# A change to a kernel

A Trainium2 kernel in raw Bass. Each change is traced through the code before it is run; then its result is given, and at the end why.

## The inputs

From the reference program:

~~~python
kernel_name = 'mk_seq_preln_d1_jaxref_r4_c9e25c'
_drawn_inputs = setup_inputs
def setup_inputs(seed: int=0):
    np.random.seed(seed)
    _w = jnp.asarray
    def _L0_attn_setup():
        import jax, jax.numpy as jnp
        import numpy as np
        B, S, D, H, R = (2, 512, 256, 16, 64)
        HD = D // H
        VOCAB = 2 * R + 1
        key = jax.random.key(seed)
        ks = jax.random.split(key, 7)
        s = 0.02
        return {'x': jax.random.normal(ks[0], (B, S, D), jnp.float32), 'W_qkv': jax.random.normal(ks[1], (D, 3 * D), jnp.float32) * s, 'b_qkv': jnp.zeros((3 * D,), jnp.float32), 'W_out': jax.random.normal(ks[2], (D, D), jnp.float32) * s, 'b_out': jnp.zeros((D,), jnp.float32), 'rel_emb_k': jax.random.normal(ks[3], (VOCAB, HD), jnp.float32) * s, 'rel_emb_v': jax.random.normal(ks[4], (VOCAB, HD), jnp.float32) * s}
    _L0_attn_in = _L0_attn_setup()
    def _L0_ffn_setup():
        import jax, jax.numpy as jnp
        import numpy as np
        BLOCK = 16
        _GRID = jnp.array([0.0, 0.5, 1.0, 1.5, 2.0, 3.0, 4.0, 6.0], dtype=jnp.float32)
        _MID = jnp.array([0.25, 0.75, 1.25, 1.75, 2.5, 3.5, 5.0], dtype=jnp.float32)
        def fp4_quant_dequant(x):
            shape = x.shape
            xb = x.reshape(shape[:-1] + (shape[-1] // BLOCK, BLOCK))
            scale = jnp.max(jnp.abs(xb), axis=-1, keepdims=True) / 6.0
            scale = jnp.maximum(scale, jnp.float32(1e-12))
            xn = xb / scale
            idx = jnp.searchsorted(_MID, jnp.abs(xn))
            q = _GRID[idx] * jnp.sign(xn) * scale
            return q.reshape(shape)
        def fp4_linear(x, w):
            xq = fp4_quant_dequant(x)
            wq = fp4_quant_dequant(w)
            return jnp.einsum('bsk,nk->bsn', xq, wq)
        key = jax.random.key(seed)
        k1, k2, k3, k4 = jax.random.split(key, 4)
        H, I = (256, 704)
        x = jax.random.normal(k1, (4, 1024, H), dtype=jnp.float32)
        w_gate = jax.random.normal(k2, (I, H), dtype=jnp.float32) * 0.02
        w_up = jax.random.normal(k3, (I, H), dtype=jnp.float32) * 0.02
        w_down = jax.random.normal(k4, (H, I), dtype=jnp.float32) * 0.02
        return {'x': x, 'w_gate': w_gate, 'w_up': w_up, 'w_down': w_down}
    _L0_ffn_in = _L0_ffn_setup()
    _d = {'L0_attn_x': _L0_attn_in['x'], 'L0_attn_W_qkv': _L0_attn_in['W_qkv'], 'L0_attn_b_qkv': _L0_attn_in['b_qkv'], 'L0_attn_W_out': _L0_attn_in['W_out'], 'L0_attn_b_out': _L0_attn_in['b_out'], 'L0_attn_rel_emb_k': _L0_attn_in['rel_emb_k'], 'L0_attn_rel_emb_v': _L0_attn_in['rel_emb_v'], 'L0_ffn_w_gate': _L0_ffn_in['w_gate'], 'L0_ffn_w_up': _L0_ffn_in['w_up'], 'L0_ffn_w_down': _L0_ffn_in['w_down']}
    _x0 = _d['L0_attn_x']
    _d['L0_attn_x'] = jax.random.normal(jax.random.fold_in(jax.random.key(seed), 1), (2, 2048, 256), dtype=_x0.dtype)
    del _x0
    return _d
def setup_inputs(seed=0):
    import zlib
    import numpy as np
    out = dict(_drawn_inputs(seed))
    spreads = {'L0_attn_b_qkv': (0.0, 0.1), 'L0_attn_b_out': (0.0, 0.1)}
    factors = {'L0_attn_W_qkv': 8.0, 'L0_attn_rel_emb_k': 8.0, 'L0_attn_rel_emb_v': 8.0}
    for name, (base, spread) in spreads.items():
        noise = np.random.default_rng([zlib.crc32(name.encode()), seed]).standard_normal(out[name].shape)
        drawn = base * np.exp(spread * noise) if base else spread * noise
        out[name] = jnp.asarray(drawn.astype(out[name].dtype))
    for name, factor in factors.items():
        out[name] = (out[name] * factor).astype(out[name].dtype)
    return out
~~~

## The kernel

This version passes the check below. Parts that the changes do not touch are left out, as marked.

~~~python
from contextlib import ExitStack
import numpy as np
import concourse.bass as bass
from concourse import mybir
F32, BF16, I32 = mybir.dt.float32, mybir.dt.bfloat16, mybir.dt.int32
ALU = mybir.AluOpType
ACT = mybir.ActivationFunctionType
AX = mybir.AxisListType
P = 128
B, S, D, H, R = 2, 2048, 256, 16, 64
HD = D // H
FFN = 704
QBLK = 16
HG = 4
NG = H // HG
GRP = B * NG
NQ = 512
QB = S // NQ
CH = NQ // P
KT = S // P
HALF = P // 2
EPS = 1e-5
PART_Q = (0, 0, 1, 0, 2, 1)
PART_K = (0, 1, 0, 2, 0, 1)
# ... lines 25 to 35 left out
def semaphores(nc, ctx, names):
    out = []
    for n in names.split():
        n, _, k = n.partition("*")
        out.append([ctx.enter_context(nc.semaphore(f"{n}{i}")) for i in range(int(k))] if k
                   else ctx.enter_context(nc.semaphore(n)))
    return out
def wait_alone(eng, passed, sem, value):
    eng.wait_ge(sem, value)
    eng.sem_inc(passed, 1)
class Chain:
    def __init__(self, eng, sem, base=0):
        self.eng, self.sem, self.base, self.n = eng, sem, base, 0
# ... lines 49 to 53 left out
    def link(self, ins):
        self.mark(ins)
        self.hold()
def constants(nc, c, rel_k, rel_v, b_qkv, F_d, skew):
    with ExitStack() as ctx:
        (k_masks, k_dma, k_toe, k_dve, k_rel, k_parts, k_pool, k_zero, k_pad, k_f) = semaphores(
# ... lines 60 to 69 left out
        vd = ctx.enter_context(nc.sbuf_tensor("rv_diff", [P, 2, HD], F32))
        zeros = ctx.enter_context(nc.sbuf_tensor("zeros", [P, H, P], F32))
        block = ctx.enter_context(nc.Block())
        last = 2 * R
        @block.gpsimd
        def _(pool):
            g = nc.gpsimd
            g.memset(c.ident[:], 0.0).then_inc(k_pool, 1)
# ... lines 78 to 92 stand in the diff
        def _(sp):
            with nc.allow_non_contiguous_dma("small tables, once"):
                sp.dma_start(relT[:], rel_k.rearrange("r d -> d r")).then_inc(k_dma, 16)
                sp.dma_start(bcol[:], b_qkv.rearrange("(t p) -> p t", p=P)).then_inc(k_dma, 16)
                for g in range(8):
                    sp.dma_start(relc[16 * g:16 * g + 16, :], rel_k[0:last + 1:last, :].rearrange("r d -> d r")).then_inc(k_dma, 16)
            sp.dma_start(bv[:], b_qkv[None, 2 * D:3 * D].broadcast_to([P, D])).then_inc(k_dma, 16)
            sp.dma_start(rv[:, 0, :], rel_v[0:1, :].broadcast_to([P, HD])).then_inc(k_dma, 16)
            sp.dma_start(rv[:, 1, :], rel_v[last:last + 1, :].broadcast_to([P, HD])).then_inc(k_dma, 16)
            sp.dma_start(rvt[:], rel_v[1:last + 1, :]).then_inc(k_dma, 16)
# ... lines 103 to 121 stand in the diff
            v = nc.vector
            ch = Chain(dve, k_dve)
            dve.wait_ge(k_dma, 16 * 14)
            ch.mark(v.tensor_sub(vd[:, 0, :], rvt[:], rv[:, 0, :]))
            ch.link(v.tensor_sub(vd[:, 1, :], rvt[:], rv[:, 1, :]))
            dve.sem_inc(k_rel, 1)
            ch.mark(v.memset(diff[:, DREL - 1:DREL], 0.0))
            ch.mark(v.tensor_sub(diff[:, 0:P], relT[:, 1:P + 1], relT[:, 0:1].broadcast_to([HD, P])))
            ch.link(v.tensor_sub(diff[:, P:DREL - 1], relT[:, 1:P], relT[:, last:last + 1].broadcast_to([HD, P - 1])))
            ch.link(v.tensor_copy(prt[:, 0, :], diff[:]))
            ch.link(v.tensor_sub(res[:, 0, :], diff[:], prt[:, 0, :]))
            ch.link(v.tensor_copy(prt[:, 1, :], res[:, 0, :]))
            ch.link(v.tensor_sub(res[:, 1, :], res[:, 0, :], prt[:, 1, :]))
            ch.link(v.tensor_copy(prt[:, 2, :], res[:, 1, :]))
            dve.sem_inc(k_parts, 1)
            qb, kb = bcol[:, 0:2], bcol[:, 2:4]
            lo, hi = relc[:, 0:1].broadcast_to([P, 2]), relc[:, 1:2].broadcast_to([P, 2])
            ch.link(v.tensor_scalar(c.bias[:, 0, :], qb, 0.25, None, ALU.mult))
            ch.link(v.tensor_add(c.bias[:, 1, :], kb, hi))
            ch.link(v.tensor_add(c.bias[:, 2, :], kb, lo))
            ch.link(v.memset(c.bias[:, 3, :], 0.0))
            bvh = bv[:].rearrange("p (h d) -> p h d", h=H)
            def wide(x):
# ... lines 145 to 154 stand in the diff
    for j in range(NBLK):
        n0 = len(sets)
        for ft in range(2):
            sets.append(("q", ft, 3, j * NQ))
# ... lines 159 to 174 left out
    with ExitStack() as ctx:
        def sb(name, shape, dt=F32):
            return ctx.enter_context(nc.sbuf_tensor(name, shape, dt))
# ... lines 178 to 194 left out
        raw = sb("raw", [P, 4, NQ])
# ... lines 196 to 199 left out
        block = ctx.enter_context(nc.Block())
        rows = {"q": dr.q_parts, "far": dr.k_far}
        TURN_AFTER = 4
        def blocks(eng, step):
# ... lines 204 to 211 left out
        def _(pool):
            with pool.Fori(0, B) as b:
                for j in range(NBLK):
                    pool.wait_ge(ln_done, b * NBLK + j + 1)
                    pool.dma_start(xt[:, j % 2], x[b, j * NQ:(j + 1) * NQ, :].rearrange("(i p) d -> p i d", p=P)).then_inc(x_in[j % 2], 16)
        @block.sync
        def _(sp):
            sp.dma_start(w[:], w_qkv.rearrange("(c p) n -> p c n", p=P)).then_inc(w_in, 16)
            with sp.Fori(0, B) as b:
                for j in range(NBLK):
                    for m in of_block[j]:
                        kind, ft, _, c0 = sets[m]
                        wait_alone(sp, passed, p3_ready, b * NS + m + 1)
                        sp.dma_start(rows[kind][:, bass.ds(b * D + ft * P, P), c0:c0 + NQ].rearrange("t r c -> r t c"),
                                     parts[:, m % SLOTS]).then_inc(set_out[m % SLOTS], 16)
                    for m in v_of[j]:
                        _, _, r0 = vops[m]
                        wait_alone(sp, passed, v_added, b * NV + m + 2)
                        sp.dma_start(dr.v_far[bass.ds(b * NG, NG), r0:r0 + P, :].rearrange("g p c -> p g c"),
                                     vs[:, m % VSLOTS].rearrange("p (g h) c -> p g (h c)", g=NG)).then_inc(v_out[m % VSLOTS], 16)
            for i in range(SLOTS):
                wait_alone(sp, passed, set_out[i], 16 * (B * NS // SLOTS + 1))
            for i in range(VSLOTS):
                wait_alone(sp, passed, v_out[i], 16 * (B * NV // VSLOTS + 1))
# ... lines 236 to 279 left out
        def _(dve):
# ... lines 281 to 310 left out
            def values(b, m, n):
                i, bi, _ = vops[m]
# ... lines 313 to 316 left out
            def step(b, j, more):
# ... lines 318 to 321 left out
                for m in ms:
                    kind, ft, bi, _ = sets[m]
# ... lines 324 to 337 left out
        def _(pe):
# ... lines 339 to 348 left out
            def step(b, j, more):
# ... lines 350 to 353 left out
                for bank in range(4):
                    col = (0 if bank < 2 else D) + (bank % 2) * P
# ... lines 356 to 374 left out
class Dram:
    def __init__(self, nc):
        def d(name, shape, dt=F32):
            return nc.dram_tensor(name, shape, dt).ap()
# ... lines 379 to 385 stand in the diff
    def __init__(self, nc, ctx):
        def sb(name, shape, dt=F32):
            return ctx.enter_context(nc.sbuf_tensor(name, shape, dt))
        self.ident = sb("ident", [P, P])
# ... lines 390 to 397 stand in the diff
EDGES = {0: (0, slice(0, HALF), slice(HALF, P), 0), QB - 1: (1, slice(HALF, P), slice(0, HALF), CH - 1)}
MIXED = [
    [(0, True, 1, 3), (2, True, 3, 1)],
# ... lines 401 to 408 left out
APER = 4
APAIRS = HG * CH
ROUND = APAIRS * APER
# ... lines 412 to 423 stand in the diff
AHEAD = sum(RATE[ASTEPS:])
assert sum(RATE) == ROUND
def place(n, ends=False):
# ... lines 427 to 430 left out
    return it * SEQ + RUNITS
def attention(nc, c, dr):
    with ExitStack() as ctx:
# ... lines 434 to 447 stand in the diff
        keys = sb("keys", [NRS, 2, HG, KW], BF16)
        qs = sb("queries", [NRS, QB, HG, NQ], BF16)
        rel = sb("rel_scores", [P, APAIRS, DREL])
        near = sb("rel_near", [P, APAIRS, 2, P])
        vals = sb("vals", [P, 2, VT, HG, 32])
        probs = sb("probs", [P, 4, 2, NQ])
        band = sb("band_probs", [P, 2, HG, CH, P])
        relp = sb("rel_products", [P, 2, NQ])
# ... lines 456 to 464 left out
        psS = ctx.enter_context(nc.psum_tensor("psS", [P, 4, NQ], F32))
        psA = ctx.enter_context(nc.psum_tensor("psA", [P, 2, NQ], F32))
        psC = ctx.enter_context(nc.psum_tensor("psC", [P, NQ], F32))
        psM = ctx.enter_context(nc.psum_tensor("psM", [P, NQ], F32))
        block = ctx.enter_context(nc.Block())
        KDMAS, VDMAS = 6, 2
        def group_rows(g):
            return bass.ds(g * HG * HD, HG * HD)
        def edges_before(it, g, qb):
# ... lines 474 to 481 stand in the diff
                for r, p in enumerate(PART_Q):
                    sp.dma_start(qs[16 * r:16 * r + 16, qb], dr.q_parts[p, group_rows(g), qb * NQ:(qb + 1) * NQ]
                                 .rearrange("(h d) c -> d h c", h=HG)).then_inc(q_in[qb], 16)
# ... lines 485 to 489 left out
            def turn_diagonals(m, turned):
                wait_alone(sp, passed, unit_done, turned)
                sp.dma_start(skew_rows(dr.skew)[:, :, 0:DREL], rel[:]).then_inc(skew_out, 16)
                wait_alone(sp, passed, skew_out, (m + 1) * 16)
# ... lines 494 to 498 left out
            def store_context(g, qb):
                wait_alone(sp, passed, norm_ready, g * QB + qb + 2)
                sp.dma_start(ctx_rows(g, qb), rden[:].rearrange("p (i t) -> p i t", i=CH)).then_inc(ctx_out, 16)
            def iteration(g, qb, before=None, last=False):
                it = g * QB + qb
# ... lines 504 to 518 stand in the diff
                    turn_diagonals(it + 1, first_of(it) + rel_place(RUNITS - 1) + 1 + 2)
                    wait_alone(sp, passed, shift_ready, it + 2)
                    store_shift(qb1)
            def ctx_rows(g, qb):
# ... lines 523 to 529 stand in the diff
            wait_alone(sp, passed, shift_ready, 1)
            store_shift(0)
            iteration(0, 0)
# ... lines 533 to 541 left out
            wait_alone(sp, passed, ctx_out, 16 * (GRP * QB + 1))
        @block.gpsimd
        def _(pool):
            def set_ones(par):
                nc.gpsimd.memset(keys[NR:NRS, par], 1.0).then_inc(ones_set, 1)
                pool.wait_ge(ones_set, par + 1)
            def zero_edge(it, qb):
                e, _, _, u = EDGES[qb]
                gone = slice(0, HALF) if e == 0 else slice(HALF, P)
                wait_alone(pool, passed, skew_in, (it + 1) * 32)
                nc.gpsimd.memset(near[:].rearrange("p (h u) e j -> p h u e j", h=HG)[:, :, u, e, gone], 0.0).then_inc(edge_zeroed, 1)
            def cut_shift(m):
                wait_alone(pool, passed, shift_copied, m + 1)
                p = nc.gpsimd
                p.tensor_copy(shift[:, 0, :], sres[:, 0, :]).then_inc(m_pool, 1)
                wait_alone(pool, passed, m_pool, m * 3 + 1)
                p.tensor_sub(sres[:, 1, :], sres[:, 0, :], shift[:, 0, :]).then_inc(m_pool, 1)
                wait_alone(pool, passed, m_pool, m * 3 + 2)
# ... lines 560 to 576 stand in the diff
                for qb in range(QB):
                    iteration(g, qb)
        @block.tensor
        def _(pe):
# ... lines 581 to 588 left out
            def max_product(qb, item):
                first, n, h, u, k, par = item
                pe.wait_ge(max_taken, first + n + 1)
                c0 = far_col(KT) + k * NQ
# ... lines 593 to 599 stand in the diff
                    bank = psS[:, 2 * (k % 2) + i // 2, :]
                    ins = t.matmul(bank[:, (i % 2) * DREL:(i % 2 + 1) * DREL], qs[0:NR, qb, k, i * P:(i + 1) * P], c.rel_rows[:],
                                   start=True, stop=True, skip_group_check=True)
                ins.then_inc(unit_ready, 1)
            def far_values(g, qb, step, ends=False):
                pe.wait_ge(unit_done, first_of(g * QB + qb) + place(2 * step + 1, ends) + 1 + 2)
# ... lines 606 to 610 left out
                ins.then_inc(pv_done, 1)
            def turn_maxima(m):
                pe.wait_ge(negm_ready, m + 1)
                t.transpose(psM[0:APAIRS, 0:P], negm[:, 1, :], c.ident[:]).then_inc(turn_ready, 1)
            def denominators(it):
                pe.wait_ge(ctx_copied, it + 2)
                for u in range(CH):
                    ins = t.matmul(psM[:, HG * u:HG * u + HG], ctxs[:, u * P:(u + 1) * P], c.sel[:, 0:P:32],
# ... lines 619 to 625 stand in the diff
                                       rcol[:, HG * u + h:HG * u + h + 1].broadcast_to([P, 32]), c.ident[:],
                                       start=True, stop=True, skip_group_check=True)
                ins.then_inc(rden_ready, 1)
            def iteration(g, par, qb, gp, first=False, last=False):
                it = g * QB + qb
                base = first_of(it)
# ... lines 632 to 682 left out
                def band_values():
                    pe.wait_ge(v_in[qb % 2], (2 * g + qb // 2 + 1) * VDMAS * 16)
                    pe.wait_ge(unit_done, base + 2 * BAND_STEPS + 2)
                    pe.wait_ge(ctx_copied, it + 1)
                    for u in range(CH):
                        for e in range(2):
                            for h in range(HG):
                                ins = t.matmul(psC[32 * h:32 * h + 32, u * P:(u + 1) * P], vals[:, qb % 2, (VLOW, VHI)[e] + u, h, :],
                                         band[:, e, h, u, :], start=(u == 0 and e == 0), stop=False, skip_group_check=True)
                    ins.then_inc(band_read, 1)
                def positions(cc, half):
                    if half == 0:
# ... lines 695 to 723 stand in the diff
                        elif kind == "S":
                            score(2 * step + half // 2, half % 2)
                            half += 1
                        elif kind == "R":
                            if not ends:
# ... lines 729 to 738 stand in the diff
                        elif kind == "B":
                            if not first:
                                turn_back(it - 1)
# ... lines 742 to 755 left out
            pe.sem_inc(pv_done, 2)
            pe.wait_ge(keys_in, KDMAS * 16)
# ... lines 758 to 780 left out
        def _(act):
# ... lines 782 to 796 left out
            def iteration(g, qb, first=False, last=False):
                it = g * QB + qb
                base = first_of(it)
                ends = last and qb == QB - 1
                for n in range(UNITS):
# ... lines 802 to 806 left out
                    src = psS[:, 2 * (place(n, ends) % 2):2 * (place(n, ends) % 2) + 2, :]
# ... lines 808 to 835 left out
        def _(dve):
# ... lines 837 to 847 left out
            def minus_max(m, g, qb):
                dve.wait_ge(max_taken, (m + 1) * ROUND + 2)
                dve.wait_ge(rel_max, (m + 1) * RUNITS)
                v.tensor_reduce(negm[:, 0, :], amax[:], AX.X, ALU.max, negate=True).then_inc(m_dve, 1)
                if qb == QB - 1:
                    dve.wait_ge(m_rel, 5 * g + 4)
                    top = relm[:].rearrange("p (h u) -> p h u", h=HG)[:, :, CH - 1]
                    v.tensor_tensor(top, top, relm_hi[:], ALU.min).then_inc(m_rel, 1)
                    dve.wait_ge(m_rel, 5 * g + 5)
                dve.wait_ge(m_dve, m + 1)
                v.scalar_tensor_tensor(negm[:, 1, :], relm[:], 0.0, negm[:, 0, :], ALU.min, ALU.add).then_inc(negm_ready, 1)
            def invert(it):
                dve.wait_ge(den_ready, it + 1)
                v.reciprocal(rcol[:], psM[:, 0:APAIRS]).then_inc(misc_taken, 1)
            def normalise(it):
                dve.wait_ge(rden_ready, it + 1)
                dve.wait_ge(ctx_out, 16 * (it + 1))
                v.tensor_mul(rden[:], ctxs[:], psM[:]).then_inc(norm_ready, 1)
            def iteration(g, qb, first=False, last=False):
                it = g * QB + qb
                base = first_of(it)
                ends = last and qb == QB - 1
                g1, qb1 = (g + 1, 0) if qb == QB - 1 else (g, qb + 1)
# ... lines 871 to 877 stand in the diff
                for step in range(STEPS):
                    if step == ASTEPS:
                        assert not todo
                        if not ends:
                            minus_max(it + 1, g1, qb1)
                            dve.wait_ge(negm_ready, it + 2)
# ... lines 884 to 891 stand in the diff
                        if step == 3 and k == 0 and not first:
                            normalise(it - 1)
# ... lines 894 to 899 left out
            dve.sem_inc(max_taken, 2)
            dve.sem_inc(misc_taken, 1)
# ... lines 902 to 908 left out
            dve.wait_ge(negm_ready, 1)
# ... lines 910 to 936 left out
    attention(nc, c, dr)
FT = -(-FFN // P)
# ... lines 939 to 945 stand in the diff
        return a[:, :, None].broadcast_to([a.shape[0], blocks, QBLK])
    link(v.tensor_reduce(scale, blk(x), AX.X, ALU.max, apply_absolute_value=True))
    link(v.tensor_scalar(scale, scale, 1.0 / 6.0, TINY, ALU.mult, ALU.max))
    link(v.reciprocal(inv, scale))
    link(v.tensor_scalar(inv, inv, 1.0 - 2.0 ** -22, None, ALU.mult))
    link(v.tensor_mul(blk(tmp), blk(x), wide(inv)))
# ... lines 952 to 959 stand in the diff
        def sb(name, shape, dt=F32):
            return ctx.enter_context(nc.sbuf_tensor(name, shape, dt))
        wgu = sb("w_gate_up_T", [P, 2, 2 * FFN])
        wd = sb("w_down_T", [P, FT, D])
        wo = sb("w_out_rows", [P, NG, D])
        ffn_weights(nc, c, w_out, b_out, w_gate, w_up, w_down, wgu, wd, wo)
        (passed, c_in, r_in, o_ready, x1_ready, var_ready, std_ready, x_dve, h_dve, xq_ready, xT_ready,
         xT_copied, gu_ready, gu_taken, silu_ready, hs_ready, hq_ready, hT_ready, hT_copied, d_ready,
         y_ready, y_out) = semaphores(
# ... lines 969 to 981 left out
        tmp = sb("f_tmp", [P, FFN])
        bits = sb("f_bits", [P, FFN])
# ... lines 984 to 997 left out
        block = ctx.enter_context(nc.Block())
# ... lines 999 to 1011 left out
        def _(pool):
            def scale_hidden(n, k):
                pool.wait_ge(hs_ready, n + 1)
                nc.gpsimd.tensor_tensor(hq[:, k].rearrange("p (b k) -> p b k", k=QBLK), hs[:, k].rearrange("p (b k) -> p b k", k=QBLK),
                                        hsc[:, k, :, None].broadcast_to([P, FFN // QBLK, QBLK]), ALU.mult).then_inc(hq_ready, 1)
            def step(n, r, left, some):
                scale_hidden(n, r % 2)
            pipeline(pool, step)
        @block.sync
        def _(sp):
            def load(m, k):
                wait_alone(sp, passed, x1_ready, m + 1)
                sp.dma_start(cx[:, k].rearrange("p g t -> p (g t)"), dr.ctx[m].rearrange("p g t -> p (g t)")).then_inc(c_in[k], 16)
                sp.dma_start(xr[:, k], xf[bass.ds(m * P, P), :]).then_inc(r_in[k], 16)
            def store(m, k):
                wait_alone(sp, passed, y_ready, m + 2)
                sp.dma_start(of[bass.ds(m * P, P), :], yo[:, k]).then_inc(y_out[k], 16)
            def step(n, r, left, some):
                if left == 3:
                    load(n + 3, (r + 1) % 2)
                if some:
                    store(n - 1, (r + 1) % 2)
            for m in range(3):
                load(m, m % 2)
            pipeline(sp, step)
            store(NT - 1, 1)
            for k in range(2):
                sp.wait_ge(y_out[k], 16 * (NT // 2 + 1))
# ... lines 1040 to 1128 left out
        def _(dve):
# ... lines 1130 to 1132 left out
                def blk(y):
                    return y.rearrange("p (b k) -> p b k", k=QBLK)
# ... lines 1135 to 1157 left out
            def x_ops(m, r, loaded, again):
                k = r % 2
                ch = Chain(dve, x_dve, m * X_LINKS)
                nb = D // QBLK
# ... lines 1162 to 1213 left out
                    ops["X"] = x_ops(n + 2, (r + 2) % 4, loads_of(n + 2), True)
# ... lines 1215 to 1228 left out
            for m in range(2):
                for _ in x_ops(m, m, loads_of(m), m > 0):
                    pass
# ... lines 1232 to 1305 stand in the diff
        c = Consts(nc, ctx)
        attention_part(nc, c, x, w_qkv, b_qkv, rel_k, rel_v, dr)
        ffn(nc, c, x, w_out, b_out, w_gate, w_up, w_down, dr, out)
_INS = ["L0_attn_x", "L0_attn_W_qkv", "L0_attn_b_qkv", "L0_attn_W_out", "L0_attn_b_out", "L0_attn_rel_emb_k",
        "L0_attn_rel_emb_v", "L0_ffn_w_gate", "L0_ffn_w_up", "L0_ffn_w_down"]
def kernel(**inputs):
# ... lines 1312 to 1317 left out
    for name in _INS:
        a = _np.ascontiguousarray(inputs[name])
        arrays[f"in_{name}"] = a
        args.append(nc.dram_tensor(f"in_{name}", a.shape, _mybir.dt.from_np(a.dtype), kind="ExternalInput").ap())
    args.append(nc.dram_tensor("out_0", (B, S, D), F32, kind="ExternalOutput").ap())
# ... lines 1323 to 1325 left out
~~~

## The check

Each version is built for the chip and then run in the instruction-level simulator with its race detector on. The run must end, and the outputs must be finite and agree with the reference within bounds. A version can fail by a data race, a semaphore race, a deadlock, NaN or inf, wrong values, a read of memory that it has not written, or a refusal by the build. The simulator fills memory that was never written with NaN and refuses most reads of bytes that still belong to an earlier tile.

## Change 1, to the kernel above

~~~diff
--- before.py
+++ after.py
@@ -78,15 +78,20 @@
             g.memset(c.mask_v[:], 1.0).then_inc(k_pool, 1)
             g.memset(c.sel[:], 0.0).then_inc(k_pool, 1)
             g.memset(zeros[:], 0.0).then_inc(k_zero, 1)
-            pool.wait_ge(k_pool, 3)
+            g.memset(c.side[:], 1.0).then_inc(k_pool, 1)
+            pool.wait_ge(k_pool, 4)
             g.affine_select(out=c.ident[:], in_=c.ident[:], compare_op=ALU.not_equal, fill=1.0, base=0,
                             pattern=[[-1, P]], channel_multiplier=1).then_inc(k_masks, 1)
             g.affine_select(out=c.mask_v[:], in_=c.mask_v[:], compare_op=ALU.is_ge, fill=0.0, base=-7 * HD,
                             pattern=[[HD, 8]], channel_multiplier=1).then_inc(k_pool, 1)
+            g.affine_select(out=c.side[:, 0, :], in_=c.side[:, 0, :], compare_op=ALU.is_ge, fill=0.0, base=0,
+                            pattern=[[-1, P]], channel_multiplier=1).then_inc(k_masks, 1)
+            g.affine_select(out=c.side[:, 1, :], in_=c.side[:, 1, :], compare_op=ALU.is_ge, fill=0.0, base=-1,
+                            pattern=[[1, P]], channel_multiplier=-1).then_inc(k_masks, 1)
             g.affine_select(out=c.sel[:].rearrange("k (h m) -> k h m", h=HG), in_=c.sel[:].rearrange("k (h m) -> k h m", h=HG),
                             compare_op=ALU.not_equal, fill=1.0, base=-HD,
                             pattern=[[-32, HG], [0, 32]], channel_multiplier=1).then_inc(k_masks, 1)
-            pool.wait_ge(k_pool, 4)
+            pool.wait_ge(k_pool, 5)
             g.affine_select(out=c.mask_v[:], in_=c.mask_v[:], compare_op=ALU.is_ge, fill=0.0, base=8 * HD - 1,
                             pattern=[[-HD, 8]], channel_multiplier=-1).then_inc(k_masks, 1)
         @block.sync
@@ -103,19 +108,16 @@
             sp.wait_ge(k_zero, 1)
             sp.dma_start(skew_rows(skew)[:, :, DREL:SKEW], zeros[:]).then_inc(k_pad, 16)
             sp.dma_start(skew[None, 0:SKEW], zeros[0:1, 0:3, :].rearrange("p a b -> p (a b)")).then_inc(k_pad, 16)
-            sp.dma_start(F_d[0, 0:P, :], zeros[:, 0, 0:HD]).then_inc(k_f, 16)
-            sp.dma_start(F_d[1, 2 * P:3 * P, :], zeros[:, 0, 0:HD]).then_inc(k_f, 16)
             sp.wait_ge(k_rel, 1)
             for e in range(2):
-                sp.dma_start(F_d[e, P:2 * P, :], vd[:, e, :]).then_inc(k_f, 16)
-            sp.wait_ge(k_f, 64)
-            for e in range(2):
-                src = bass.AP(F_d.tensor, F_d[e, P * e:P * e + 1, :].offset, [[HD, P], [1, P * HD]])
-                sp.dma_start(c.tv[:, e, :, :].rearrange("p y d -> p (y d)"), src).then_inc(k_toe, 16)
+                sp.dma_start(F_d[P * (1 - e):P * (2 - e), :], vd[:, e, :]).then_inc(k_f, 16)
+            sp.wait_ge(k_f, 32)
+            src = bass.AP(F_d.tensor, F_d[0:1, :].offset, [[HD, P], [1, P * HD]])
+            sp.dma_start(c.tv[:].rearrange("p y d -> p (y d)"), src).then_inc(k_toe, 16)
             sp.wait_ge(k_parts, 1)
             for r, p in enumerate(PART_K):
                 sp.dma_start(c.rel_rows[16 * r:16 * r + 16, :], prt[:, p, :]).then_inc(k_toe, 16)
-            sp.wait_ge(k_toe, 8 * 16)
+            sp.wait_ge(k_toe, 7 * 16)
             sp.wait_ge(k_pad, 32)
         @block.vector
         def _(dve):
@@ -145,10 +147,12 @@
                 return x[:, None, :].broadcast_to([P, H, HD])
             ch.link(v.tensor_add(c.vbias[:, 0], bvh, wide(rv[:, 1, :])))
             ch.link(v.tensor_add(c.vbias[:, 1], bvh, wide(rv[:, 0, :])))
-            dve.wait_ge(k_masks, 3)
+            dve.wait_ge(k_masks, 5)
             ch.link(v.tensor_add(c.mask_q[:], c.mask_v[:, 0:4], c.mask_v[:, 4:8]))
             ch.link(v.memset(c.fold[:], 0.0))
-            ch.link(v.tensor_reduce(c.fold[:, 0:HD], c.ident[:].rearrange("p (g d) -> p d g", d=HD), AX.X, ALU.add))
+            for half in range(2):
+                rows = slice(64 * half, 64 * half + 64)
+                ch.link(v.tensor_reduce(c.fold[rows, half, 0:HD], c.ident[rows].rearrange("p (g d) -> p d g", d=HD), AX.X, ALU.add))
 def projections(nc, c, x, w_qkv, dr):
     NBLK = S // NQ
     sets, of_block = [], []
@@ -379,7 +383,7 @@
         self.q_parts = d("q_parts", [3, B * D, S], BF16)
         self.k_far = d("k_far", [3, B * D, FARW], BF16)
         self.v_far = d("v_far", [GRP, FARW, P])
-        self.rel_v = d("rel_v_ext", [2, 3 * P, HD])
+        self.rel_v = d("rel_v_ext", [2 * P, HD])
         self.skew = d("rel_skew", [(H * P + 1) * SKEW])
         self.ctx = d("ctx_d", [B * KT, P, HG, P])
 class Consts:
@@ -390,8 +394,9 @@
         self.mask_v = sb("mask_v", [P, 8])
         self.mask_q = sb("mask_q", [P, 4])
         self.sel = sb("sel", [P, P])
-        self.fold = sb("fold", [P, 32])
-        self.tv = sb("tv", [P, 2, P, HD])
+        self.fold = sb("fold", [P, 2, 32])
+        self.tv = sb("tv", [P, P, HD])
+        self.side = sb("side", [P, 2, P])
         self.rel_rows = sb("rel_rows", [NR, DREL], BF16)
 STEPS = 16
 BAND_STEPS, MIX_STEPS = 2, 3
@@ -412,12 +417,12 @@
 RSTEP = 4
 RUNITS = APAIRS // 4
 SEQ = UNITS + RUNITS
-PSTEP = 4
+PSTEP = 8
 ORDER = (
-    "SMSMVMSMSMM", "SMSMMSMSMMD", "SMSMVMBSSM", "SMSSMSMVM",
-    "SMSSMSRMVPMP", "SMSSMSRMVFPMP", "SMSSMSRMVFPMP", "SMSSMSRMVFPMP",
-    "SMSSMSMVMF", "SMSSMSVM", "SMSSMSMVM", "SMSSMSVM",
-    "SMSSMSMVM", "SMSSMSVMT", "SMSSMSMVM", "SMSSMSVM",
+    "SMSMVMSMSMMM", "SMSMMSMMSMMD", "SMSMVMMBSSM", "SMSSMSVM",
+    "SMSSMSMVRM", "SMSSMSVRM", "SMSSMSMVRM", "SMSSMSVRM",
+    "SMSSMSMVMP", "SMSSMSMVMP", "SMSSMSMVFMP", "SMSSMSMVMP",
+    "SMSSMSVMF", "SMSSMSVMT", "SMSSMSVM", "SMSSMSVM",
 )
 RATE = tuple(x.count("M") for x in ORDER)
 ASTEPS = 13
@@ -434,14 +439,14 @@
         def sb(name, shape, dt=F32):
             return ctx.enter_context(nc.sbuf_tensor(name, shape, dt))
         (passed, keys_in, q_in, v_in, skew_out, skew_in, edge_zeroed, shift_in, ones_set, unit_ready,
-         unit_done, pv_done, band_read, edge_cleared,
-         max_ready, max_taken, m_dve, m_rel, m_pool, shift_copied, negm_ready, pos_ready, den_ready, rden_ready,
+         unit_done, pv_done, band_read, side_cut, band_mixed,
+         m_edge, max_ready, max_taken, m_dve, m_rel, m_pool, shift_copied, negm_ready, pos_ready, den_ready, rden_ready,
          turn_ready, rel_max, misc_taken,
          shift_ready, ctx_copied,
          norm_ready, ctx_out) = semaphores(
             nc, ctx,
             "passed keys_in q_in*4 v_in*2 skew_out skew_in edge_zeroed shift_in*4 ones_set unit_ready "
-            "unit_done pv_done band_read edge_cleared max_ready max_taken m_dve m_rel m_pool shift_copied negm_ready "
+            "unit_done pv_done band_read side_cut band_mixed m_edge max_ready max_taken m_dve m_rel m_pool shift_copied negm_ready "
             "pos_ready den_ready rden_ready turn_ready rel_max misc_taken "
             "shift_ready ctx_copied "
             "norm_ready ctx_out")
@@ -474,8 +479,9 @@
             return 2 * g + (1 if qb == 0 else 2)
         @block.sync
         def _(sp):
-            def load_keys(g, par):
-                for r, p in enumerate(PART_K):
+            def load_keys(g, par, rows):
+                for r in rows:
+                    p = PART_K[r]
                     sp.dma_start(keys[16 * r:16 * r + 16, par], dr.k_far[p, group_rows(g), P:FAR]
                                  .rearrange("(h d) c -> d h c", h=HG)).then_inc(keys_in, 16)
             def load_queries(g, qb):
@@ -504,15 +510,15 @@
                 ends = last and qb == QB - 1
                 g1, qb1 = (g + 1, 0) if qb == QB - 1 else (g, qb + 1)
                 wait_alone(sp, passed, unit_ready, first_of(it) + 1)
-                if qb == 0 and not last:
-                    wait_alone(sp, passed, keys_in, (g + 1) * KDMAS * 16)
-                    load_keys(g + 1, (g + 1) % 2)
                 if not (last and qb >= QB - 2):
                     g2, qb2 = (g, qb + 2) if qb < 2 else (g + 1, qb - 2)
                     load_queries(g2, qb2)
                 if not ends:
                     wait_alone(sp, passed, pv_done, it * VALUE_STEPS + 2)
                     load_values(g1, qb1)
+                if qb < 3 and not last:
+                    wait_alone(sp, passed, keys_in, (g * KDMAS + KDMAS + 2 * qb) * 16)
+                    load_keys(g + 1, (g + 1) % 2, (2 * qb, 2 * qb + 1))
                 if before is not None:
                     store_context(before, (qb - 1) % QB)
                 if not ends:
@@ -523,7 +529,7 @@
                 b, gg = g // NG, g % NG
                 return dr.ctx[bass.ds(b * KT + qb * CH, CH), :, gg, :].rearrange("i p t -> p i t")
             load_queries(0, 0)
-            load_keys(0, 0)
+            load_keys(0, 0, range(KDMAS))
             load_queries(0, 1)
             load_values(0, 0)
             turn_diagonals(0, RUNITS + 2)
@@ -560,17 +566,25 @@
                 p.tensor_copy(shift[:, 1, :], sres[:, 1, :]).then_inc(m_pool, 1)
                 wait_alone(pool, passed, m_pool, m * 3 + 3)
                 p.tensor_sub(shift[:, 2, :], sres[:, 1, :], shift[:, 1, :]).then_inc(shift_ready, 1)
-            def clear_edge(it, qb):
-                e, far, _, u = EDGES[qb]
+            def mix_band(g, it, qb):
+                p = nc.gpsimd
                 wait_alone(pool, passed, band_read, it + 1)
-                nc.gpsimd.memset(band[far, e, :, u, :], 0.0).then_inc(edge_cleared, 1)
+                for e in range(2):
+                    both = band[:, e].rearrange("p h u q -> p (h u) q")
+                    p.tensor_mul(both, both, c.side[:, e, None, :].broadcast_to([P, APAIRS, P])).then_inc(side_cut, 1)
+                wait_alone(pool, passed, side_cut, it * 2 + 2)
+                if qb in EDGES:
+                    e, far, _, u = EDGES[qb]
+                    p.memset(band[far, e, :, u, :], 0.0).then_inc(m_edge, 1)
+                    wait_alone(pool, passed, m_edge, edges_before(it, g, qb))
+                p.tensor_add(band[:, 0].rearrange("p h u q -> p (h u q)"), band[:, 0].rearrange("p h u q -> p (h u q)"),
+                             band[:, 1].rearrange("p h u q -> p (h u q)")).then_inc(band_mixed, 1)
             def iteration(g, qb):
                 it = g * QB + qb
                 if qb in EDGES:
                     zero_edge(it, qb)
                 cut_shift(it)
-                if qb in EDGES:
-                    clear_edge(it, qb)
+                mix_band(g, it, qb)
             set_ones(0)
             set_ones(1)
             with pool.Fori(0, GRP) as g:
@@ -593,7 +607,7 @@
                 t.matmul(psA[:, n % 2, :], qs[0:NR, qb, h, u * P:(u + 1) * P], keys[0:NR, par, h, c0:c0 + NQ],
                          start=True, stop=True).then_inc(max_ready, 1)
             def misc_base(it):
-                return it * 5 + 1
+                return it * 3 + 1
             def rel_products(m, qb, k, at):
                 pe.wait_ge(unit_done, at + 1)
                 for i in range(4):
@@ -619,7 +633,7 @@
                                    start=True, stop=True, skip_group_check=True)
                 ins.then_inc(den_ready, 1)
             def turn_back(it):
-                pe.wait_ge(misc_taken, misc_base(it) + 5)
+                pe.wait_ge(misc_taken, misc_base(it) + 3)
                 for u in range(CH):
                     for h in range(HG):
                         ins = t.matmul(psM[32 * h:32 * h + 32, u * P:(u + 1) * P],
@@ -695,29 +709,29 @@
                         pe.wait_ge(misc_taken, misc_base(it) + cc)
                         if cc == 0:
                             pe.wait_ge(norm_ready, it + 1)
-                        if cc == 0 and qb in EDGES:
-                            pe.wait_ge(edge_cleared, edges_before(it, g, qb))
+                            pe.wait_ge(band_mixed, it + 1)
+                    src = band[:, 0].rearrange("p h u (b q) -> p (h u) b q", q=4)
                     for r in range(4 * half, 4 * half + 4):
-                        block = 8 * cc + r
-                        y = P - 4 - 4 * block
-                        for e in range(2):
-                            src = band[:, e].rearrange("p h u (r q) -> p (h u) r q", q=4)
-                            ins = t.matmul(psM[64 * e:64 * e + 64, r * 64:(r + 1) * 64].rearrange("p (x q) -> p x q", q=4),
-                                           c.tv[:, e, y:y + 4, :].rearrange("p y d -> p (y d)"), src[:, :, block, :],
+                        for side in range(2):
+                            block = 16 * cc + 2 * r + side
+                            y = P - 4 - 4 * block
+                            ins = t.matmul(psM[64 * side:64 * side + 64, r * 64:(r + 1) * 64].rearrange("p (x q) -> p x q", q=4),
+                                           c.tv[:, y:y + 4, :].rearrange("p y d -> p (y d)"), src[:, :, block, :],
                                            start=True, stop=True, skip_group_check=True)
                     if half == 1:
                         ins.then_inc(pos_ready, 1)
                 def fold_positions(cc):
                     pe.wait_ge(misc_taken, misc_base(it) + cc + 1)
-                    for h in range(HG):
-                        src = relp[:, cc % 2, :].rearrange("p (h u q) -> p h u q", h=HG, u=CH)[:, h]
-                        out = psC[32 * h:32 * h + 32, :].rearrange("p (u r q) -> p u r q", u=CH, r=4)[:, :, cc, :]
-                        t.matmul(out, c.fold[:], src, start=False, stop=False, skip_group_check=True)
+                    for side in range(2):
+                        for h in range(HG):
+                            src = relp[:, cc % 2, :].rearrange("p (h u r q) -> p h u r q", h=HG, u=CH, q=4)[:, h]
+                            out = psC[32 * h:32 * h + 32, :].rearrange("p (u c r s q) -> p u c r s q", u=CH, c=2, r=8, s=2)
+                            t.matmul(out[:, :, cc, :, side, :], c.fold[:, side, :], src, start=False, stop=False, skip_group_check=True)
                 for step in range(STEPS):
                     if step == ASTEPS:
                         start_ahead()
                     score = near_half if step < BAND_STEPS else far_half
-                    half, part = 0, 0
+                    half = 0
                     for kind in ORDER[step]:
                         if kind == "M":
                             some(1)
@@ -729,10 +743,9 @@
                                 k = step - RSTEP
                                 rel_products(it + 1, qb1, k, base + rel_place(k))
                         elif kind == "P":
-                            positions(step - PSTEP, part)
-                            part += 1
+                            positions(*divmod(step - PSTEP, 2))
                         elif kind == "F":
-                            fold_positions(step - PSTEP - 1)
+                            fold_positions((step - PSTEP) // 2 - 1)
                         elif kind == "D":
                             if not first:
                                 denominators(it - 1)
@@ -871,7 +884,7 @@
                 todo = [] if ends else [((it + 1) * ROUND, n) for n in range(AHEAD, ROUND)]
                 ahead = [] if last and qb >= QB - 2 else [((it + 2) * ROUND, n) for n in range(AHEAD)]
                 def mask_positions(cc):
-                    dve.wait_ge(pos_ready, it * 4 + cc + 1)
+                    dve.wait_ge(pos_ready, it * 2 + cc + 1)
                     v.tensor_tensor(relp[:, cc % 2, :].rearrange("p (x r q) -> p r x q", r=8, q=4),
                                     psM[:].rearrange("p (r x q) -> p r x q", r=8, q=4),
                                     c.mask_q[:, None, None, :].broadcast_to([P, 8, APAIRS, 4]), ALU.mult).then_inc(misc_taken, 1)
@@ -884,8 +897,8 @@
                         todo.extend(ahead)
                     if step == 2 and not first:
                         invert(it - 1)
-                    if PSTEP < step <= PSTEP + 4:
-                        mask_positions(step - PSTEP - 1)
+                    if step in (PSTEP + 2, PSTEP + 4):
+                        mask_positions((step - PSTEP) // 2 - 1)
                     for k in range(RATE[step]):
                         if todo:
                             take(*todo.pop(0))
@@ -939,7 +952,7 @@
 FLAST = FFN - (FT - 1) * P
 GU = FFN // 2
 TINY = 1e-12
-def fp4(v, link, x, scale, inv, tmp, bits, out, blocks):
+def fp4_grid(v, link, x, scale, inv, tmp, bits, blocks):
     def blk(a):
         return a.rearrange("p (b k) -> p b k", k=QBLK)
     def wide(a):
@@ -952,8 +965,7 @@
     link(v.tensor_scalar(bits.bitcast(I32), tmp.bitcast(I32), 0x7F800000, None, ALU.bitwise_and))
     link(v.tensor_scalar(bits, bits, 1.0, BF, ALU.max, ALU.mult))
     link(v.tensor_add(tmp, tmp, bits))
-    link(v.tensor_sub(tmp, tmp, bits))
-    return v.tensor_mul(blk(out), blk(tmp), wide(scale))
+    return v.tensor_sub(tmp, tmp, bits)
 def ffn(nc, c, x, w_out, b_out, w_gate, w_up, w_down, dr, out):
     NT = B * S // P
     with ExitStack() as ctx:
@@ -1232,74 +1244,103 @@
             pipeline(dve, step)
             y_part(NT - 1, 3, loads_of(NT - 1))
 def ffn_weights(nc, c, w_out, b_out, w_gate, w_up, w_down, wgu, wd, wo):
-    tiles = []
-    for which in range(2):
-        for f in range(FT):
-            tiles.append((P if f < FT - 1 else FLAST, D, which, f))
-    for f in range(D // P):
-        tiles.append((P, FFN, 2, f))
+    KD = D // P
     with ExitStack() as ctx:
         def sb(name, shape, dt=F32):
             return ctx.enter_context(nc.sbuf_tensor(name, shape, dt))
-        (w_in, w_dve, w_q, w_T, w_copied, o_in, o_zero) = semaphores(
+        (w_in, w_dve, w_pad, w_grid, w_q, w_T, w_copied, o_in, o_zero) = semaphores(
             nc, ctx,
-            "w_in*2 w_dve w_q w_T w_copied o_in o_zero")
-        raw = sb("w_raw", [P, 2, FFN])
-        tmp = sb("w_tmp", [P, FFN])
-        bits = sb("w_bits", [P, FFN])
-        sc = sb("w_scale", [P, 2, FFN // QBLK])
-        wq = sb("w_quant", [P, 2, FFN])
-        psW = ctx.enter_context(nc.psum_tensor("psW", [P, 2, 2, NQ], F32))
+            "w_in*3 w_dve w_pad w_grid w_q w_T w_copied o_in o_zero")
+        raw = [sb(f"w_raw{i}", [P, FT, D] if i < 2 else [P, KD, FFN]) for i in range(3)]
+        wq = [sb(f"w_quant{i}", [P, FT, D] if i < 2 else [P, KD, FFN]) for i in range(3)]
+        tmp = sb("w_tmp", [P, 2, FT * D])
+        bits = sb("w_bits", [P, FT * D])
+        sc = sb("w_scale", [P, 3, 2, FT * D // QBLK])
+        psW = [ctx.enter_context(nc.psum_tensor(f"psW{i}", [P, KD, 2, NQ], F32)) for i in range(2)]
         block = ctx.enter_context(nc.Block())
         srcs = [w_gate, w_up, w_down]
+        WHOLE = (FT - 1) * P
+        def flat(y):
+            return y[:].rearrange("p f d -> p (f d)")
         @block.sync
         def _(sp):
+            sp.wait_ge(w_pad, 2)
+            for i in range(2):
+                sp.dma_start(raw[i][:, 0:FT - 1, :], srcs[i][0:WHOLE, :].rearrange("(f p) d -> p f d", p=P)).then_inc(w_in[i], 16)
+                sp.dma_start(raw[i][0:FLAST, FT - 1, :], srcs[i][WHOLE:FFN, :]).then_inc(w_in[i], 16)
+            sp.dma_start(raw[2][:], w_down.rearrange("(k p) f -> p k f", p=P)).then_inc(w_in[2], 16)
             sp.wait_ge(o_zero, 1)
             for h in range(HG):
                 sp.dma_start(wo[32 * h:32 * h + HD], w_out.rearrange("(g h d) n -> h d g n", g=NG, h=HG)[h]).then_inc(o_in, 16)
             sp.dma_start(wo[HD:HD + 1, 0, :], b_out[None, :]).then_inc(o_in, 16)
-            for n, (rows, width, which, f) in enumerate(tiles):
-                if n >= 2:
-                    sp.wait_ge(w_q, n - 1)
-                sp.dma_start(raw[0:rows, n % 2, 0:width], srcs[which][f * P:f * P + rows, :]).then_inc(w_in[n % 2], 16)
             sp.wait_ge(o_in, 16 * (HG + 1))
+        @block.gpsimd
+        def _(pool):
+            for i in range(2):
+                nc.gpsimd.memset(raw[i][FLAST:P, FT - 1, :], 1.0).then_inc(w_pad, 1)
+            nc.gpsimd.memset(wo[:], 0.0).then_inc(o_zero, 1)
+            for i in range(2):
+                pool.wait_ge(w_grid, i + 1)
+                blocks = FT * D // QBLK
+                nc.gpsimd.tensor_tensor(flat(wq[i]).rearrange("p (b k) -> p b k", k=QBLK),
+                                        tmp[:, i].rearrange("p (b k) -> p b k", k=QBLK),
+                                        sc[:, i, 0, :, None].broadcast_to([P, blocks, QBLK]), ALU.mult).then_inc(w_q, 1)
         @block.vector
         def _(dve):
             v = nc.vector
-            v.memset(wo[:], 0.0).then_inc(o_zero, 1)
             ch = Chain(dve, w_dve)
-            for n, (rows, width, which, f) in enumerate(tiles):
+            for i in range(3):
+                width = FT * D if i < 2 else KD * FFN
                 nb = width // QBLK
-                dve.wait_ge(w_in[n % 2], 16 * (n // 2 + 1))
-                if n >= 2:
-                    dve.wait_ge(w_T, n - 1)
-                fp4(v, ch.link, raw[0:rows, n % 2, 0:width], sc[0:rows, 0, 0:nb], sc[0:rows, 1, 0:nb], tmp[0:rows, 0:width],
-                    bits[0:rows, 0:width], wq[0:rows, n % 2, 0:width], nb).then_inc(w_q, 1)
-                dve.wait_ge(w_q, n + 1)
+                dve.wait_ge(w_in[i], 32 if i < 2 else 16)
+                if i == 2:
+                    dve.wait_ge(w_q, 1)
+                grid = fp4_grid(v, ch.link, flat(raw[i]), sc[:, i, 0, 0:nb], sc[:, i, 1, 0:nb], tmp[:, i % 2, 0:width],
+                                bits[:, 0:width], nb)
+                if i < 2:
+                    grid.then_inc(w_grid, 1)
+                    dve.wait_ge(w_grid, i + 1)
+                else:
+                    ch.link(grid)
+                    dve.wait_ge(w_q, 2)
+                    v.tensor_mul(flat(wq[i]).rearrange("p (b k) -> p b k", k=QBLK),
+                                 tmp[:, i % 2, 0:width].rearrange("p (b k) -> p b k", k=QBLK),
+                                 sc[:, i, 0, 0:nb, None].broadcast_to([P, nb, QBLK])).then_inc(w_q, 1)
         @block.tensor
         def _(pe):
-            for n, (rows, width, which, f) in enumerate(tiles):
-                pe.wait_ge(w_q, n + 1)
-                if n >= 2:
-                    pe.wait_ge(w_copied, n - 1)
-                for k in range(-(-width // P)):
-                    w = min(P, width - k * P)
-                    ins = nc.tensor.transpose(psW[0:w, n % 2, k // 4, (k % 4) * P:(k % 4) * P + rows], wq[0:rows, n % 2, k * P:k * P + w],
-                                              c.ident[0:rows, 0:rows])
-                ins.then_inc(w_T, 1)
+            for i in range(2):
+                pe.wait_ge(w_q, i + 1)
+                for k in range(KD):
+                    for f in range(FT):
+                        ins = nc.tensor.transpose(psW[i][:, k, f // 4, (f % 4) * P:(f % 4 + 1) * P], wq[i][:, f, k * P:(k + 1) * P],
+                                                  c.ident[:])
+                    ins.then_inc(w_T, 1)
+            pe.wait_ge(w_q, 3)
+            pe.wait_ge(w_copied, KD)
+            for f in range(FT):
+                w = P if f < FT - 1 else FLAST
+                for k in range(KD):
+                    col = (f % 2) * D + k * P
+                    ins = nc.tensor.transpose(psW[0][0:w, f // 4, f // 2 % 2, col:col + P],
+                                              wq[2][:, k, f * P:f * P + w], c.ident[:])
+                if f % 2 == 1:
+                    ins.then_inc(w_T, 1)
         @block.scalar
         def _(act):
-            for n, (rows, width, which, f) in enumerate(tiles):
-                act.wait_ge(w_T, n + 1)
-                for k in range(-(-width // P)):
-                    w = min(P, width - k * P)
-                    src = psW[0:w, n % 2, k // 4, (k % 4) * P:(k % 4) * P + rows]
-                    if which < 2:
-                        dst = wgu[:, k, which * FFN + f * P:which * FFN + f * P + rows]
-                    else:
-                        dst = wd[0:w, k, f * P:f * P + rows]
-                    ins = nc.scalar.copy(dst, src)
-                ins.then_inc(w_copied, 1)
+            a = nc.scalar
+            for i in range(2):
+                for k in range(KD):
+                    act.wait_ge(w_T, i * KD + k + 1)
+                    a.copy(wgu[:, k, i * FFN:i * FFN + NQ], psW[i][:, k, 0, :])
+                    a.copy(wgu[:, k, i * FFN + NQ:(i + 1) * FFN], psW[i][:, k, 1, 0:FFN - NQ]).then_inc(w_copied, 1)
+            for j in range(FT // 2):
+                act.wait_ge(w_T, 2 * KD + j + 1)
+                src = psW[0][:, j // 2, j % 2, :].rearrange("p (f d) -> p f d", f=2)
+                if j < FT // 2 - 1:
+                    a.copy(wd[:, 2 * j:2 * j + 2, :], src).then_inc(w_copied, 1)
+                else:
+                    a.copy(wd[:, 2 * j, :], src[:, 0])
+                    a.copy(wd[0:FLAST, 2 * j + 1, :], src[0:FLAST, 1]).then_inc(w_copied, 1)
 def transformer_layer(nc, x, w_qkv, b_qkv, w_out, b_out, rel_k, rel_v, w_gate, w_up, w_down, out):
     dr = Dram(nc)
     with ExitStack() as ctx:
~~~

### Trace

1. Hunks in order.
- constants, pool: new `c.side` [128,2,128], one memset and two selects; `k_pool` waits 4, 5.
- constants, sp: `F_d` is [256,16], two writes, `k_f` 32, one `tv` load, `k_toe` 7*16.
- constants, dve: `k_masks` 5; `c.fold` [128,2,32] written per 64-row half.
- `Dram`, `Consts`: the matching shapes.
- `PSTEP` 8, new `ORDER`.
- Semaphores: `side_cut`, `band_mixed`, `m_edge` replace `edge_cleared`.
- `load_keys` spread over qb 0, 1, 2 on `keys_in`.
- pool: `mix_band` rewrites `band`.
- pe: `misc_base` 3 per iteration; `positions` on `psM`; `fold_positions` on `psC`; P and F indices.
- dve: `pos_ready` 2 per iteration.
- `fp4` becomes `fp4_grid`; `ffn_weights` rebuilt with `psW[0]`, `psW[1]`, `w_pad`, `w_grid`.

2. Constants counts. `k_pool`: memsets of ident, mask_v, sel, side give 4; the first mask_v select gives 5. `k_masks`: ident, side 0, side 1, sel, mask_v give 5. `k_f`: 2 DMAs, 32. `k_toe`: 1 + 6 DMAs, 112. Each wait equals its full sum. `k_rel` follows `ch.link`, which holds.

3. `tv` bounds and content. e=0 writes rows 128..255, e=1 rows 0..127. The source reads up to 127*16 + 2047 = 4079 < 4096, so `tv[p,y] = F[p+y]`, all written. With y = 127 − q: p+y ≥ 128 when p > q, selecting `vd[0]`; p ≤ q selects `vd[1]`. The old tables were nonzero on the same triangles: e=0 rows 128.. (p > q), e=1 with offset 128, rows below 256 (p ≤ q). So `band[:,0]` must keep p > q and `band[:,1]` p ≤ q.

4. Do the masks keep those triangles? Here `band` is indexed [p, ..., q] and `side[p, e, j]` with j = q. The select semantics follow from `ident`: expression p − j, `not_equal` keeps the input 0, fill 1.0 lands where p = j. So the input stays where the comparison holds. Side 0: `base=0, pattern=[[-1, P]], channel_multiplier=1`, `is_ge`: keeps p − j ≥ 0, that is p ≥ q. Side 1: `base=-1`, −p + j − 1 ≥ 0: keeps p < q. The diagonal p = q goes to e=0, where step 3 put it with e=1. That depends on the row-to-y order, tested next.

5. Row order inside a block. `y = P - 4 - 4 * block`; the stationary holds y..y+3, output row group s (16 rows each) uses y+s, for columns q' = 0..3 of the block, q = 4·block + q'. `mask_q` picks s for q'. `mask_v` keeps p + 16j − 112 ≥ 0 and 127 − 16j − p ≥ 0, so with group g = p//16, j = 7 − g. `mask_q[p,j] = mask_v[j] + mask_v[j+4]`: groups 4..7 give j = 3..0, groups 0..3 give j+4 = 7..4, j = 3..0. So q' = 3 − s and y+s = 124 − 4·block + 3 − q' = 127 − q. Step 3 stands: at p = q the row is F[127], now `vd[127,1]` = `rel_v[128] − rel_v[128]` = 0, since `rvt` holds rows 1..128 and `rv[:,1]` row 128. On the diagonal the table value is zero, so which half supplies the probability has no effect. Off the diagonal masks and triangles agree: p = q+1 gives F[128] = `vd[0,0]` with side 0 kept. Closed by the zero row.

6. `positions`. cc 0..1, r 0..7, side 0..1: block 0..31, y from 124 to 0. Output partitions 0..63 or 64..127, 64 columns each, r·64 up to 512; both halves fill `psM` wholly before `pos_ready`. `fold[p, half, d]` sums ident columns with the same d over rows of that half and is zero elsewhere from the memset, so each side contracts only its 64 partitions. `relp` is laid out (x r q) = (h u r q), 4·4·8·4 = 512. Output column = u·128 + c·64 + r·8 + s·4 + q = u·128 + 4·block + q. The output AP has dims u, r, q, the source has three after `[:, h]`; shapes [32,4,8,4] and [128,4,8,4] match. `start=False` adds onto columns `band_values` wrote.

7. `ORDER`. M counts: 8, 8, 5, 3, 4, 3, 4, 3, 4, 4, 4, 4, 3, 4, 3, 3. The sum must be 64. Recount by letter: "SMSMVMSMSMMM" 7; "SMSMMSMMSMMD" 7; "SMSMVMMBSSM" 5; then 3, 4, 3, 4, 3; steps 8..11 "SMSSMSMVMP" 4 each; "SMSSMSVMF" 3; "SMSSMSMVMT" 4; 3; 3. Sum: 19 + 17 + 16 + 3 + 10 = 65. Recount of steps 13..15 and 3..7: "SMSSMSMVMT" M at 2, 5, 7, 9: 4. "SMSSMSVM": 3. "SMSSMSMVRM": 4. "SMSSMSVRM": 3. Step 0: S M S M V M S M S M M M: 7. Step 1: S M S M M S M M S M M D: 7. Step 2: S M S M V M M B S S M: 5. Steps 8, 9, 11: 4; step 10 "SMSSMSMVFMP": 4. Step 12: 3. The total stays 65.

8. Test of the counting against the passing `ORDER`: "SMSMVMSMSMM" 6, "SMSMMSMSMMD" 6, "SMSMVMBSSM" 4, "SMSSMSMVM" 4, steps 4..7 ("SMSSMSRMVPMP") 4 each, "SMSSMSMVMF" 4, then 3, 4, 3, 4, "SMSSMSVMT" 3, 4, 3. Sum: 20 + 16 + 4 + 14 + 10 = 64 = `ROUND` = 16·4. The method is sound. New running sum: 7, 14, 19, 22, 26, 29, 33, 36, 40, 44, 48, 52, 55, 59, 62, 65. `RATE = tuple(x.count("M") for x in ORDER)` and `assert sum(RATE) == ROUND` sit at module level, so 65 ≠ 64 raises before anything is built.

9. `misc_taken`, briefly: preset 1; cc 0 waits 3·it+1, reached by `invert(it−1)`; masks give +1, +2; `turn_back` waits 3·it+4. P at steps 8..11 gives (0,0), (0,1), (1,0), (1,1); F at 10 and 12 gives cc 0, 1; dve masks at steps 10 and 12 wait 2·it+1, 2·it+2. The prologue and T handling are left out.

10. `keys_in`: waits 6g+6, +8, +10 DMAs, each equal to all loads issued so far. `mix_band`: `side_cut` 2 per iteration, `m_edge` uses the old edge count, the add follows both waits.

11. `ffn_weights`: FT 6, FLAST 64; pads cover partitions 64..127 before the DMAs through `w_pad`. `tmp[:,0]` reuse waits `w_q` 1; the third increment waits `w_q` 2. `psW` takes 2·4 banks = 8. `w_copied` 2 frees `psW[0]`. Down transposes: f 0,1 bank (0,0), f 2,3 bank (0,1), f 4,5 bank (1,0), each copied after its `w_T`. Whether the hidden FFN lines still call `fp4` is left out; step 8 comes first regardless.

12. Weighing. The M count of the new `ORDER` is 65 against `ROUND` 64, and the assert is certain to fire on load, ahead of any simulation. The other traced places close. The forecast is a refusal at build.

Verdict before the run: the build refuses it (chance of passing: 3 in 100).

### Result

The version failed with a data race.

~~~text
RaceCondition: Serialization hazard (Pool instruction with Q7 core 0 writing SBUF partitions 64-79 then Pool instruction with Q7 core 4 writing SBUF partitions 64-79): the earlier instruction is Pool instruction #292 and engine Pool is only synchronized with Pool instructions through #290 when the current instruction issues; two Q7 cores both reading, or both writing, the same 16 SBUF partitions at the same time can corrupt data and hang the Pool engine (seen on trn2 hardware). Make the Pool engine wait for the earlier instruction's completion before it issues the current one.
Earlier instruction:
I-26172 :  PL Memset out=[dt.float32@w_raw1_set+99584:[[1536, 64], [1, 256]]] mode=Const constant=1065353216  update:S[w_pad]++1
Current instruction:
I-26173 :  PL Memset out=[dt.float32@w_out_rows_set:[[1024, 128], [1, 1024]]] mode=Const constant=0  update:S[o_zero]++1
~~~

## Trying a fix

The message names Pool memset I-26172, on `w_raw1_set`, 64 partitions, then I-26173 on `w_out_rows_set`, 128 partitions. Pool is synchronized only through #290, while the first is #292. `raw[i][FLAST:P, FT - 1, :]` starts at partition 64; cores count from the operand's start, so core 0 writes 64-79. `wo[:]` starts at 0, so core 4 writes 64-79. The added line `nc.gpsimd.memset(wo[:], 0.0)` follows with no wait; only `sp` waits for `w_pad`. Pool must wait for both pads, `w_pad` 2, before this memset. Swapping the memsets would keep the mismatch. The two pads share their core mapping; the later products start at 0, like `wo`. In `mix_band`, the waits on `side_cut` and `m_edge` already separate the edge memset that starts at 64.

~~~diff
--- before.py
+++ after.py
@@ -1279,4 +1279,5 @@
             for i in range(2):
                 nc.gpsimd.memset(raw[i][FLAST:P, FT - 1, :], 1.0).then_inc(w_pad, 1)
+            pool.wait_ge(w_pad, 2)
             nc.gpsimd.memset(wo[:], 0.0).then_inc(o_zero, 1)
             for i in range(2):
~~~

Both pads must now complete before `wo` is cleared, so core 0 of a pad and core 4 of the clear cannot meet. `w_pad` reaches exactly 2 from instructions ahead of the wait, so no deadlock arises, and no space changes. The remaining risk is a second fault hidden in the rebuilt `ffn_weights` or in the values; its recounted `w_q`, `w_T` and `w_copied` waits agree with the increments, so a pass is likely. Chance of passing: 88 in 100.

The patched version passed the check.

The run confirms that Pool's wait for `w_pad` 2 ends the reported race and that no second fault stood behind it in the check; the patched version was not run on a chip. It cures the fault: both pads complete before the clear starts. It gives up only the overlap of that clear with the pads, and `wo` stays on GpSimd, as the change meant.

## Why change 1 failed

Two Q7 cores must not both read, or both write, the same 16 SBUF partitions at the same time; here both write, in different tensors. The rule comes from the message. The Trainium skill, GPSIMD Engine Reference, states the ground for it: consecutive Pool instructions are no barrier between cores. Before the change `wo` was zeroed on VectorE and the pads did not exist, so the Pool queue held neither memset. The message says that such an overlap can corrupt data and hang the Pool engine, as seen on trn2 hardware; this kernel was not run on a chip.

The trace in hindsight. Step 7 copied step 13 of `ORDER` as "SMSSMSMVMT" and counted 4; the diff prints "SMSSMSVMT", which has 3. The counts are 7, 7, 5, 3, 4, 3, 4, 3, 4, 4, 4, 4, 3, 3, 3, 3, sum 64 = `ROUND`. Step 8's "65 ≠ 64 raises", step 11's "step 8 comes first regardless" and step 12's certain assert are false; step 8's running sums 59, 62 and 65 should read 58, 61 and 64. Step 8 tested the method on the old strings, which could not show that a new one had been miscopied. The patched version keeps this `ORDER`.

Step 11 says "pads cover partitions 64..127 before the DMAs through `w_pad`" and for the pads checks only that cross-engine order, so step 12's "The other traced places close" is false too. No step, step 1 included, notes that `memset(wo[:], 0.0)` moved from `dve` to `pool`. `mix_band` fences its partial memset with `side_cut` and `m_edge` waits, a contrast visible before the run.

To carry over. When a change adds or moves GpSimd instructions, compare the start partitions of every two Pool compute instructions with no completion wait, explicit drain or draining barrier between them, not of neighbours alone: where both read, or both write, the same partitions from different starts, different cores can serve those partitions at the same time, even in different tensors. Before resting a verdict on a count that breaks an assert, recopy the strings from the diff.
